# Attention projection with the bias added as three bf16 parts, and the transpose, projection and evacuation pipelines of the attention and relation stages reordered

A Trainium2 kernel in raw Bass, reviewed for correctness before it was run.

## The reference

~~~python
import numpy as np
import jax
import jax.numpy as jnp
def _softmax(x, axis=-1):
    return jax.nn.softmax(x, axis=axis)
def _gelu(x):
    return jax.nn.gelu(x, approximate=True)
def _silu(x):
    return jax.nn.silu(x)
def _sigmoid(x):
    return jax.nn.sigmoid(x)
def _layernorm(x, axis=-1, eps=1e-05):
    m = jnp.mean(x, axis=axis, keepdims=True)
    v = jnp.var(x, axis=axis, keepdims=True)
    return (x - m) / jnp.sqrt(v + eps)
def _scatter_add(tgt, idx, src, axis=0):
    return tgt.at[idx].add(src)
def _segment_sum(src, seg, n):
    return jax.ops.segment_sum(src, seg, n)
kernel_name = 'mk_gnn_resnorm_d2_gnn_r8_7038e7'
def setup_inputs(seed: int=0):
    np.random.seed(seed)
    _w = jnp.asarray
    def _rec_inputs():
        import jax
        import jax.numpy as jnp
        _gk = jax.random.key(seed)
        x = -0.000202 + 1 * jax.random.normal(jax.random.fold_in(_gk, 1), (12500, 64), jnp.float32)
        src = jax.random.randint(jax.random.fold_in(_gk, 2), (200000,), 0, 12500, jnp.int32)
        dst = jnp.minimum((12500 * jax.random.uniform(jax.random.fold_in(_gk, 3), (200000,)) ** 2.0).astype(jnp.int32), 99999)
        _o = jnp.argsort(dst, stable=True)
        src = src[_o]
        dst = dst[_o]
        edge_type_16 = jax.random.randint(jax.random.fold_in(_gk, 13), (200000,), 0, 16, jnp.int32)
        return (x, src, dst, edge_type_16)
    x, src, dst, edge_type_16 = _rec_inputs()
    def _L0_gnn_setup():
        import jax, jax.numpy as jnp
        import numpy as np
        N = 12500
        E = 100000
        D = 64
        H = 2
        F = 64
        L = 3
        SLOPE = 0.2
        def _gat_layer(x, src, dst, W, b, a, Wr):
            xl = (x @ W + b).reshape(-1, H, F)
            s = jax.nn.leaky_relu(xl[dst] + xl[src], SLOPE)
            logits = jnp.einsum('ehf,hf->eh', s, a)
            m = jax.ops.segment_max(logits, dst, num_segments=N)
            ex = jnp.exp(logits - m[dst])
            denom = jax.ops.segment_sum(ex, dst, num_segments=N)
            alpha = ex / denom[dst]
            out = jax.ops.segment_sum(xl[src] * alpha[:, :, None], dst, num_segments=N)
            out = out + (x @ Wr)[:, None, :]
            out = jax.nn.elu(out)
            return out.mean(axis=1)
        key = jax.random.key(seed)
        ks = jax.random.split(key, 6)
        x = jax.random.normal(ks[0], (N, D), dtype=jnp.float32)
        edge_index = jax.random.randint(ks[1], (2, E), 0, N, dtype=jnp.int64)
        W = jax.random.normal(ks[2], (L, D, H * F), dtype=jnp.float32) / np.sqrt(D)
        b = jnp.zeros((L, H * F), dtype=jnp.float32)
        attn = jax.random.normal(ks[3], (L, H, F), dtype=jnp.float32) / np.sqrt(F)
        Wr = jax.random.normal(ks[4], (L, D, F), dtype=jnp.float32) / np.sqrt(D)
        return {'x': x, 'edge_index': edge_index, 'W': W, 'b': b, 'attn': attn, 'Wr': Wr}
    _L0_gnn_all = _L0_gnn_setup()
    _L0_gnn_in = {k: v for k, v in _L0_gnn_all.items() if k in ('W', 'b', 'attn', 'Wr')}
    del _L0_gnn_all
    def _L1_gnn_setup():
        import jax, jax.numpy as jnp
        import numpy as np
        N_NODES = 12500
        N_EDGES = 125000
        D_IN = 64
        D_OUT = 64
        N_RELS = 16
        key = jax.random.key(seed)
        k1, k2, k3, k4, k5 = jax.random.split(key, 5)
        feat = jax.random.normal(k1, (N_NODES, D_IN), dtype=jnp.float32)
        weight = jax.random.normal(k2, (N_RELS, D_IN, D_OUT), dtype=jnp.float32) * 0.05
        src = jax.random.randint(k3, (N_EDGES,), 0, N_NODES)
        dst = jax.random.randint(k4, (N_EDGES,), 0, N_NODES)
        etypes = jax.random.randint(k5, (N_EDGES,), 0, N_RELS)
        return {'feat': feat, 'weight': weight, 'src': src, 'dst': dst, 'etypes': etypes}
    _L1_gnn_all = _L1_gnn_setup()
    _L1_gnn_in = {k: v for k, v in _L1_gnn_all.items() if k in ('weight',)}
    del _L1_gnn_all
    return {'x': x, 'src': src, 'dst': dst, 'edge_type_16': edge_type_16, 'L0_gnn_W': _L0_gnn_in['W'], 'L0_gnn_b': _L0_gnn_in['b'], 'L0_gnn_attn': _L0_gnn_in['attn'], 'L0_gnn_Wr': _L0_gnn_in['Wr'], 'L1_gnn_weight': _L1_gnn_in['weight']}
def reference(x, src, dst, edge_type_16, L0_gnn_W, L0_gnn_b, L0_gnn_attn, L0_gnn_Wr, L1_gnn_weight):
    import jax
    import jax.numpy as jnp
    def _L0_gnn_ref(x, edge_index, W, b, attn, Wr):
        import jax, jax.numpy as jnp
        import numpy as np
        N = 12500
        E = 100000
        D = 64
        H = 2
        F = 64
        L = 3
        SLOPE = 0.2
        def _gat_layer(x, src, dst, W, b, a, Wr):
            xl = (x @ W + b).reshape(-1, H, F)
            s = jax.nn.leaky_relu(xl[dst] + xl[src], SLOPE)
            logits = jnp.einsum('ehf,hf->eh', s, a)
            m = jax.ops.segment_max(logits, dst, num_segments=N)
            ex = jnp.exp(logits - m[dst])
            denom = jax.ops.segment_sum(ex, dst, num_segments=N)
            alpha = ex / denom[dst]
            out = jax.ops.segment_sum(xl[src] * alpha[:, :, None], dst, num_segments=N)
            out = out + (x @ Wr)[:, None, :]
            out = jax.nn.elu(out)
            return out.mean(axis=1)
        src, dst = (edge_index[0], edge_index[1])
        h = x
        for l in range(L):
            h = _gat_layer(h, src, dst, W[l], b[l], attn[l], Wr[l])
        return h
    def _L1_gnn_ref(feat, weight, src, dst, etypes):
        import jax, jax.numpy as jnp
        import numpy as np
        N_NODES = 12500
        N_EDGES = 125000
        D_IN = 64
        D_OUT = 64
        N_RELS = 16
        h = feat[src]
        n_rels = weight.shape[0]
        e, d_out = (h.shape[0], weight.shape[2])
        def step(m, rw):
            r, w_r = rw
            mask = jnp.where(etypes == r, 1.0, 0.0).astype(h.dtype)
            m = m + mask[:, None] * (h @ w_r)
            return (m, None)
        m0 = jnp.zeros((e, d_out), dtype=h.dtype)
        m, _ = jax.lax.scan(step, m0, (jnp.arange(n_rels), weight))
        out = jax.ops.segment_sum(m, dst, num_segments=feat.shape[0])
        return out
    edge_index = jnp.stack([src, dst])
    x = _layernorm(x + _L0_gnn_ref(x, edge_index, L0_gnn_W, L0_gnn_b, L0_gnn_attn, L0_gnn_Wr), axis=-1)
    x = _layernorm(x + _L1_gnn_ref(x, L1_gnn_weight, src, dst, edge_type_16), axis=-1)
    return x
_drawn_inputs = setup_inputs
def setup_inputs(seed=0):
    import zlib
    import numpy as np
    out = dict(_drawn_inputs(seed))
    spreads = {'L0_gnn_b': (0.0, 0.1)}
    factors = {}
    for name, (base, spread) in spreads.items():
        noise = np.random.default_rng([zlib.crc32(name.encode()), seed]).standard_normal(out[name].shape)
        drawn = base * np.exp(spread * noise) if base else spread * noise
        out[name] = jnp.asarray(drawn.astype(out[name].dtype))
    for name, factor in factors.items():
        out[name] = (out[name] * factor).astype(out[name].dtype)
    return out
~~~

## The kernel before

This version passed the check below.

Parts that the change does not touch are left out, as marked.

~~~python
from contextlib import ExitStack
import concourse.bass as bass
from concourse import mybir
ALU = mybir.AluOpType
ACT = mybir.ActivationFunctionType
F32 = mybir.dt.float32
BF16 = mybir.dt.bfloat16
I32 = mybir.dt.int32
AX_X = mybir.AxisListType.X
P = 128
NODES, EDGES, D = 12500, 200000, 64
HEADS, LAYERS, RELS = 2, 3, 16
HF = HEADS * D
WINDOWS = -(-NODES // P)
LAST = NODES - (WINDOWS - 1) * P
BINS = WINDOWS + 1
PAD_NODE = WINDOWS * P
COLS = 1565
TILES = 5
RANK_GROUPS = COLS // TILES
GROUP = 4
SLOTS = 1760
UNIT = 2
UNITS = SLOTS // UNIT
UNIT_COLS = -(-UNITS // P)
LOG_UNIT = (UNIT * P).bit_length() - 1
GROUPS = SLOTS // GROUP
SLOT_COLS = -(-SLOTS // P)
LOG_LANE = (SLOTS - 1).bit_length()
REC = 4
BIG = float(2.0 ** 100)
# ... lines 32 to 34 left out
def constants(nc, k):
    with nc.semaphore("iota_done") as iota_done, nc.semaphore("made") as made, nc.Block() as block:
# ... lines 37 to 61 left out
def order_edges(nc, k, src, dst, rel, recs, wtab_dram, wtab, node_rows_dram, dst_rows_dram):
    with ExitStack() as ctx:
        def sb(name, shape, dt):
            return ctx.enter_context(nc.sbuf_tensor(name, shape, dt))
# ... lines 66 to 79 left out
def count_edges(nc, k, o, src, dst, rel, recs, wtab_dram, wtab, node_rows_dram, dst_rows_dram):
    with ExitStack() as ctx:
        def sb(name, shape, dt):
            return ctx.enter_context(nc.sbuf_tensor(name, shape, dt))
        def sem(name):
            return ctx.enter_context(nc.semaphore(name))
# ... lines 86 to 111 left out
        ps_total = ctx.enter_context(nc.psum_tensor("ps_total", [P, BINS + 1], F32))
        ps_bad = ctx.enter_context(nc.psum_tensor("ps_bad", [P, 2], F32))
# ... lines 114 to 146 left out
        def _(dve):
# ... lines 148 to 173 left out
            nc.vector.tensor_copy(rec[:, :, 2], node_rel[:, :]).then_inc(rec_ready, 1)
            nc.vector.tensor_tensor(junk[:, 1:COLS], win[:, 1:COLS], win[:, 0:COLS - 1], ALU.subtract).then_inc(chain, 1)
            dve.wait_ge(chain, 8)
            nc.vector.tensor_scalar(junk[:, 1:COLS], junk[:, 1:COLS], 0.0, None, ALU.is_lt, ALU.add, accum_out=bad[:, 0:1]).then_inc(chain, 1)
# ... lines 178 to 180 left out
            dve.wait_ge(chain, 11)
            nc.vector.tensor_scalar(want[:, :], total[:, :], lane_start[:, 0:1], 0.0, ALU.subtract, ALU.max).then_inc(chain, 1)
            dve.wait_ge(chain, 12)
            nc.vector.scalar_tensor_tensor(out=want[:, :], in0=want[:, :], scalar=float(COLS), in1=below[:, :],
                                           op0=ALU.min, op1=ALU.subtract).then_inc(chain, 1)
            dve.wait_ge(chain, 13)
            nc.vector.tensor_scalar(want[:, :], want[:, :], 0.0, None, ALU.not_equal, ALU.add, accum_out=bad[:, 1:2]).then_inc(chain, 1)
# ... lines 188 to 195 left out
            nc.vector.scalar_tensor_tensor(out=count[:, :], in0=total[:, 1:BINS + 1], scalar=float(UNIT * P - 1), in1=total[:, 0:BINS],
                                           op0=ALU.add, op1=ALU.subtract).then_inc(chain, 1)
            dve.wait_ge(chain, 19)
            nc.vector.tensor_scalar(whole[:, :], count[:, :], LOG_UNIT, None, ALU.logical_shift_right).then_inc(chain, 1)
# ... lines 200 to 210 left out
            nc.vector.scalar_tensor_tensor(out=runs[:, :], in0=last_block[:, 1:BINS + 1], scalar=float(UNIT - 1), in1=first_block[:, 0:BINS],
                                           op0=ALU.add, op1=ALU.subtract).then_inc(chain, 1)
            dve.wait_ge(chain, 28)
            nc.vector.tensor_scalar(run_units[:, :], runs[:, :], LOG_UNIT - 7, None, ALU.logical_shift_right).then_inc(chain, 1)
# ... lines 215 to 218 left out
            dve.wait_ge(chain, 31)
            nc.vector.tensor_tensor(run_unitsf[:, :], run_unitsf[:, :], wholef[:, :], ALU.subtract).then_inc(chain, 1)
            dve.wait_ge(chain, 32)
            nc.vector.scalar_tensor_tensor(out=wholef[:, :], in0=run_unitsf[:, :], scalar=in_order[:, 0:1], in1=wholef[:, :],
                                           op0=ALU.mult, op1=ALU.add).then_inc(chain, 1)
            dve.wait_ge(chain, 33)
            nc.vector.tensor_tensor_scan(upto[:, :], k["ones"][:, 0:BINS], wholef[:, :], 0.0, ALU.mult, ALU.add).then_inc(chain, 1)
            dve.wait_ge(chain, 34)
            nc.vector.tensor_tensor(excl[:, :], upto[:, :], wholef[:, :], ALU.subtract).then_inc(chain, 1)
            dve.wait_ge(chain, 35)
            nc.vector.tensor_scalar(base[:, 0, :], excl[:, :], float(UNIT * P), None, ALU.mult).then_inc(chain, 1)
# ... lines 230 to 235 left out
def gather_runs(nc, k, o, recs, node_rows_dram, dst_rows_dram):
    with ExitStack() as ctx:
        def sb(name, shape, dt):
            return ctx.enter_context(nc.sbuf_tensor(name, shape, dt))
        def sem(name):
            return ctx.enter_context(nc.semaphore(name))
        blank, upto, excl, first_block = (o[n] for n in ("blank", "upto", "before_units", "first_block"))
        J = SLOT_COLS
# ... lines 244 to 254 left out
        ps_t = [ctx.enter_context(nc.psum_tensor(f"ps_t{i}", [P, 4 * P], F32)) for i in range(2)]
# ... lines 256 to 259 left out
        ROUNDS = -(-J // 4)
        @block.vector
        def _(dve):
            with dve.If(flag_of(nc, k, mybir.EngineType.DVE) == 1):
# ... lines 264 to 266 left out
                dve.wait_ge(chain, 2)
                nc.vector.tensor_tensor(rise[:, :], start[:, 1:BINS], start[:, 0:WINDOWS], ALU.subtract).then_inc(chain, 1)
                nc.vector.tensor_tensor(past[:, :, :], ends[:, 0:WINDOWS].unsqueeze(1).to_broadcast([P, J, WINDOWS]),
                                        k["slot_id"][:, :].unsqueeze(2).to_broadcast([P, J, WINDOWS]), ALU.is_le).then_inc(chain, 1)
                dve.wait_ge(chain, 4)
                nc.vector.tensor_reduce(w128[:, :], past[:, :, :], AX_X, ALU.add).then_inc(chain, 1)
                dve.wait_ge(chain, 5)
                nc.vector.tensor_scalar(w128[:, :], w128[:, :], float(P), None, ALU.mult).then_inc(chain, 1)
                nc.vector.tensor_tensor(past[:, :, :], past[:, :, :], rise[:, :].unsqueeze(1).to_broadcast([P, J, WINDOWS]), ALU.mult).then_inc(chain, 1)
                dve.wait_ge(chain, 7)
                nc.vector.tensor_reduce(run[:, :], past[:, :, :], AX_X, ALU.add).then_inc(chain, 1)
# ... lines 278 to 282 left out
                dve.wait_ge(gathered, 16 * 2 * J)
                nc.vector.tensor_copy(place[:, :, :], rows[:, 0, :, :]).then_inc(chain, 1)
                nc.vector.tensor_copy(code[:, :, :], rows[:, 1, :, :]).then_inc(chain, 1)
                dve.wait_ge(chain, 11)
                nc.vector.tensor_tensor(place[:, :, :], place[:, :, :], w128[:, :].unsqueeze(2).to_broadcast(wide), ALU.subtract).then_inc(chain, 1)
                dve.wait_ge(chain, 12)
                nc.vector.tensor_scalar(inside[:, :, :], place[:, :, :], float(P), None, ALU.is_lt).then_inc(chain, 1)
# ... lines 290 to 297 left out
                for r in range(ROUNDS):
                    n = min(4 * P, SLOTS - r * 4 * P)
                    slots = slice(r * 4 * P, r * 4 * P + n)
                    dve.wait_ge(turned, r + 1)
                    nc.vector.tensor_scalar(blank[:, slots, 1].bitcast(F32), ps_t[0][:, 0:n], 1.0, None, ALU.subtract).then_inc(taken, 1)
                    nc.vector.tensor_scalar(blank[:, slots, 2], ps_t[1][:, 0:n], float(PAD_NODE * RELS), None, ALU.add).then_inc(taken, 1)
                dve.wait_ge(taken, 2 * ROUNDS)
# ... lines 305 to 315 left out
        def _(pe):
            with pe.If(flag_of(nc, k, mybir.EngineType.PE) == 1):
                pe.wait_ge(fields_ready, 2)
                for r in range(ROUNDS):
                    if r:
                        pe.wait_ge(taken, 2 * r)
                    for n, field in enumerate((place, code)):
                        for j in range(r * 4, min(J, r * 4 + 4)):
                            last = nc.tensor.transpose(ps_t[n][:, (j % 4) * P:(j % 4 + 1) * P], field[:, j, :], k["ident"][:, :])
                    last.then_inc(turned, 1)
        @block.sync
        def _(sp):
# ... lines 328 to 331 left out
def scatter_records(nc, k, o, recs):
    with ExitStack() as ctx:
        def sb(name, shape, dt):
            return ctx.enter_context(nc.sbuf_tensor(name, shape, dt))
        def ps(name, shape, dt=F32):
            return ctx.enter_context(nc.psum_tensor(name, shape, dt))
        def sem(name):
            return ctx.enter_context(nc.semaphore(name))
# ... lines 340 to 376 left out
        def _(dve):
            with dve.If(flag_of(nc, k, mybir.EngineType.DVE) == 0):
# ... lines 379 to 386 left out
                def place(g, b, first):
# ... lines 388 to 391 left out
                    nc.vector.tensor_tensor(rank[:, b, :, :], ps_rank[b][:, :, :],
                                            base[:, b, :].unsqueeze(1).to_broadcast([P, TILES, BINS]), ALU.add).then_inc(step, 1)
                    nc.vector.tensor_tensor(base[:, 1 - b, :], ps_sum[b][:, :], base[:, b, :], ALU.add).then_inc(step, 1)
                    dve.wait_ge(step, s + 2)
# ... lines 396 to 440 left out
def attention_layers(nc, k, t, W, bias, attn, Wr, recs, table, wtab):
    STEPS = GROUPS
    BODY = 8
    SHARE = 2
    LOGITS, NORM, CHANGE, MESSAGE, SUM, ADD = 1, 2, 2, 3, 4, 5
    with ExitStack() as ctx:
        def sb(name, shape, dt=F32):
            return ctx.enter_context(nc.sbuf_tensor(name, shape, dt))
        def sem(name):
            return ctx.enter_context(nc.semaphore(name))
# ... lines 451 to 453 left out
        a2 = sb("a2", [P, P])
        arep = sb("arep", [P, HEADS, P], BF16)
        rec = sb("rec_in", [P, BODY, GROUP, REC], I32)
        xs = sb("xs", [P, BODY * GROUP, HF])
        hot = sb("hot_e", [P, BODY, GROUP, P])
        hotT = sb("hotT", [P, 4, GROUP * P], BF16)
        maskT = sb("maskT", [P, 2, GROUP * P], BF16)
        zl = sb("zl", [P, 4, GROUP * P])
        hs = zl[:, 2, 0:2 * P].rearrange("p (b c) -> p b c", b=2)
        hT = zl[:, 2, 2 * P:4 * P].rearrange("p (b c) -> p b c", b=2)
        wcat = xs[:, 0:3, :].rearrange("p a f -> p (a f)").rearrange("p (a f) -> p a f", a=2)
        brow = xs[0:1, 3, :]
        xl32 = zl[:, 0, :].rearrange("p (b a f) -> p b a f", b=2, a=2)
        rest = zl[:, 1, :].rearrange("p (b a f) -> p b a f", b=2, a=2)
        tmax = sb("tmax", [P, 2, 2, HEADS])
        nmb = sb("nmb", [P, BODY, 2, HEADS], BF16)
        dif = sb("dif", [P, BODY, 2, HEADS])
        corr = sb("corr", [P, BODY, 2, HEADS])
        msg = sb("msg", [P, 2, GROUP, HEADS, D + 1])
        rden = msg[:, 0, :, :, :].rearrange("p s h f -> p (s h f)")[:, 0:WINDOWS * HEADS].rearrange("p (w h) -> p w h", h=HEADS)
        ps_z = [banks[i][:, :] for i in range(2)]
        ps_l = [banks[2 + i][:, :].rearrange("p (h e) -> p h e", h=HEADS) for i in range(2)]
        ps_s = [banks[4 + i][:, 0:2 * HEADS * (D + 1)].rearrange("p (u h f) -> p u h f", u=2, h=HEADS) for i in range(2)]
        ps_d = banks[6][:, :].rearrange("p (s c) -> p s c", s=GROUP)
        ps_hot = banks[7][:, :].bitcast(BF16)[:, 0:GROUP * P]
        ps_hT = [banks[i][:, 0:P] for i in range(2)]
        ps_y = [banks[2 + i][:, 0:2 * (HF + D)].rearrange("p (a f) -> p a f", a=2) for i in range(2)]
        weights_loaded, a_ready, zeroed, cleared = sem("weights_loaded"), sem("a_ready"), sem("zeroed"), sem("cleared")
        hs_ready, hT_ps, hT_ready, y_ready = sem("hs_ready"), sem("hT_ps"), sem("hT_ready"), sem("y_ready")
        y_kept, y_split = sem("y_kept"), sem("y_split")
        xl_ready, stored, split = sem("xl_ready"), [sem("stored0"), sem("stored1")], sem("split")
        zero_row = sem("zero_row")
        rec_loaded = [sem(f"rec_loaded{i}") for i in range(BODY)]
        gathered = [sem(f"gathered{i}") for i in range(BODY)]
        gather_begun = sem("gather_begun")
        hot_ready, hotT_ps, hotT_ready = sem("hot_ready_e"), sem("hotT_ps"), sem("hotT_ready")
        z_ready, z02_ready, zl_ready, logits_ready = sem("z_ready"), sem("z02_ready"), sem("zl_ready"), sem("logits_ready")
        tile_max, nm_ready, dif_ready, max_saved = sem("tile_max"), sem("nm_ready"), sem("dif_ready"), sem("max_saved")
        mask_ready = sem("mask_ready")
        d_ready, p_ready, c_ready = sem("d_ready"), sem("p_ready"), sem("c_ready")
        msg_ready, msg_ready2 = sem("msg_ready"), sem("msg_ready2")
        s_ready, acc_done = sem("s_ready"), sem("acc_done")
        fin, elu_in, elu_exp, node_done = sem("fin"), sem("elu_in"), sem("elu_exp"), sem("node_done")
        block = ctx.enter_context(nc.Block())
        PAIRS = WINDOWS // 2
        ONE = {"skip_group_check": True}
# ... lines 500 to 519 left out
        def _(sp):
            with sp.Fori(0, LAYERS) as l:
                sp.wait_ge(node_done, l + 1)
                for a in range(2):
                    half = slice(a * D, a * D + D)
                    sp.dma_start(wcat[half, a, 0:HF], W[bass.ds(l, 1)].rearrange("l d f -> (l d) f")).then_inc(weights_loaded, 16)
                    sp.dma_start(wcat[half, a, HF:HF + D], Wr[bass.ds(l, 1)].rearrange("l d f -> (l d) f")).then_inc(weights_loaded, 16)
                sp.dma_start(brow[0:1, :], bias[bass.ds(l, 1), :]).then_inc(weights_loaded, 16)
                with nc.allow_non_contiguous_dma(reason="128 numbers, one for each lane"):
                    sp.dma_start(acol[:, 0:1], attn[bass.ds(l, 1)].rearrange("l h f -> (h f) l")).then_inc(weights_loaded, 16)
# ... lines 530 to 549 left out
        def _(pool):
            nc.gpsimd.memset(hot[0:1, 0, 0, :], 0.0).then_inc(zeroed, 1)
            pool.wait_ge(zeroed, 1)
            pool.dma_start(table[PAD_NODE:PAD_NODE + 1, :], hot[0:1, 0, 0, 0:HF]).then_inc(zero_row, 16)
            pool.wait_ge(zero_row, 16)
            with pool.Fori(0, LAYERS) as l:
                pool.wait_ge(stored[0], (l + 1) * (16 * (PAIRS // 2 + 1)))
# ... lines 557 to 572 left out
                    for i in range(0, BODY, 2):
                        gather(n * BODY, i, False)
        @block.tensor
        def _(pe):
            with pe.Fori(0, LAYERS) as l:
                def turn(j, b):
                    pe.wait_ge(hs_ready, l * PAIRS + j + 1)
                    nc.tensor.transpose(ps_hT[b], hs[:, b, :], k["ident"][:, :]).then_inc(hT_ps, 1)
                def project(j, b, first):
                    pe.wait_ge(hT_ready, l * PAIRS + j + 1)
                    if not first:
                        pe.wait_ge(y_kept, l * PAIRS + j - 1)
                    nc.tensor.matmul(ps_y[b][:, :, 0:HF], k["ones"][0:1, :],
                                     brow[0:1, :].unsqueeze(1).to_broadcast([1, 2, HF]), start=True, stop=False, **ONE)
                    nc.tensor.matmul(ps_y[b][:, :, :], hT[:, b, :], wcat[:, :, :], start=False, stop=True, **ONE).then_inc(y_ready, 1)
                pe.wait_ge(weights_loaded, l * 96 + 96)
                turn(0, 0)
                turn(1, 1)
                project(0, 0, True)
                turn(2, 0)
                project(1, 1, True)
                with pe.Fori(1, PAIRS // 2) as n:
                    turn(n * 2 + 1, 1)
                    project(n * 2, 0, False)
                    turn(n * 2 + 2, 0)
                    project(n * 2 + 1, 1, False)
                project(PAIRS - 1, 0, False)
                pe.wait_ge(a_ready, l * 4 + 4)
                values = {}
                def turn_hot(first, i, l):
                    pe.wait_ge(hot_ready, l * STEPS + first + (i + 1))
                    for s in range(GROUP):
                        last = nc.tensor.transpose(ps_hot[:, s * P:s * P + P],
                                                   hot[:, i % BODY, s, :].bitcast(BF16)[:, 1:2 * P:2], k["ident_bf"][:, :])
                    last.then_inc(hotT_ps, 1)
                def step(first, i, l):
                    g = l * STEPS + first + i
                    if stage(first, i, 0):
# ... lines 611 to 665 left out
        def _(act):
            with act.Fori(0, LAYERS) as l:
                def rows(j, b, first):
                    if not first:
                        act.wait_ge(hT_ps, l * PAIRS + j - 1)
                    nc.scalar.activation(hs[:, b, :], h[:, bass.ds(j * (2 * D), 2 * D)], ACT.Copy).then_inc(hs_ready, 1)
                def turned(j, b, first):
                    act.wait_ge(hT_ps, l * PAIRS + j + 1)
                    if not first:
                        act.wait_ge(y_ready, l * PAIRS + j - 1)
                    nc.scalar.activation(hT[:, b, :], ps_hT[b], ACT.Copy).then_inc(hT_ready, 1)
                def keep(j, b, first):
                    act.wait_ge(y_ready, l * PAIRS + j + 1)
                    if not first:
                        n = PAIRS // 2 + 1 if b == 0 else PAIRS // 2
                        act.wait_ge(stored[b], l * (16 * n) + (j // 2) * 16)
                        act.wait_ge(split, l * (3 * PAIRS + 1) + (j * 3 - 2))
                    nc.scalar.activation(xl32[:, b, :, :], ps_y[b][:, :, 0:HF], ACT.Copy).then_inc(xl_ready, 1)
                    nc.scalar.activation(h[:, bass.ds(j * (2 * D), 2 * D)].rearrange("p (a f) -> p a f", a=2),
                                         ps_y[b][:, :, HF:HF + D], ACT.Copy).then_inc(y_kept, 1)
                act.wait_ge(node_done, l + 1)
                rows(0, 0, True)
                turned(0, 0, True)
                rows(1, 1, True)
                turned(1, 1, True)
                keep(0, 0, True)
                rows(2, 0, False)
                turned(2, 0, False)
                keep(1, 1, True)
                with act.Fori(1, PAIRS // 2) as n:
                    for o, b in ((1, 1), (2, 0)):
                        rows(n * 2 + o, b, False)
                        turned(n * 2 + o, b, False)
                        keep(n * 2 + (o - 1), 1 - b, False)
                keep(PAIRS - 1, 0, False)
                def turned_hot(first, i, l):
                    act.wait_ge(hotT_ps, l * STEPS + first + (i + 1))
                    nc.scalar.activation(hotT[:, i % 4, :], ps_hot, ACT.Copy).then_inc(hotT_ready, 1)
                def step(first, i, l):
                    g = l * STEPS + first + i
                    if stage(first, i, 0):
                        act.wait_ge(z_ready, g + 1)
                        nc.scalar.activation(zl[:, i % 4, :], ps_z[i % 2], ACT.Copy, scale=0.2).then_inc(z02_ready, 1)
                        nc.scalar.activation(maskT[:, i % 2, :], hotT[:, i % 4, :], ACT.Copy, scale=BIG, bias=-BIG).then_inc(mask_ready, 1)
                    if stage(first, i, -1):
                        turned_hot(first, i + 1, l)
                    if stage(first, i, MESSAGE):
                        j = (i - MESSAGE) % BODY
                        act.wait_ge(p_ready, g - (MESSAGE - 1))
                        for s in range(SHARE, GROUP):
                            for hd in range(HEADS):
# ... lines 717 to 719 left out
                    if stage(first, i, NORM):
                        j = (i - NORM) % BODY
                        act.wait_ge(d_ready, g - (NORM - 1))
                        if later(first, i, NORM + 2):
                            act.wait_ge(s_ready, g - (NORM + 1))
                        nc.scalar.activation(msg[:, j % 2, :, :, D], ps_d[:, :, 0:HEADS], ACT.Exp).then_inc(p_ready, 1)
                    if stage(first, i, CHANGE):
                        j = (i - CHANGE) % BODY
                        act.wait_ge(dif_ready, (g - (CHANGE - 1)) * 2)
                        nc.scalar.activation(corr[:, j, :, :], dif[:, j, :, :], ACT.Exp).then_inc(c_ready, 1)
                turned_hot(0, 0, l)
                steps(act, l, step)
                act.wait_ge(elu_in, l + 1)
                low = xls[:, :].bitcast(F32)[:, 0:WINDOWS * HF]
                nc.scalar.activation(low, low, ACT.Exp).then_inc(elu_exp, 1)
        @block.vector
        def _(dve):
            nc.vector.memset(wcat[:, :, :], 0.0).then_inc(node_done, 1)
            nc.vector.memset(a2[:, :], 0.0).then_inc(cleared, 1)
            nc.vector.memset(arep[:, :, :], 0.0).then_inc(cleared, 1)
            nc.vector.memset(nmb[:, :, :], 0.0).then_inc(cleared, 1)
            dve.wait_ge(cleared, 3)
            dve.wait_ge(zero_row, 16)
            with dve.Fori(0, LAYERS) as l:
                nc.vector.memset(xls[:, WINDOWS * 3 * HF:BINS * 3 * HF], 0.0).then_inc(split, 1)
                dve.wait_ge(weights_loaded, l * 96 + 96)
                for hd in range(HEADS):
                    half = slice(hd * D, hd * D + D)
                    nc.vector.tensor_copy(a2[half, hd:hd + 1], acol[half, 0:1]).then_inc(a_ready, 1)
                    nc.vector.tensor_copy(arep[half, hd, :], acol[half, 0:1].to_broadcast([D, P])).then_inc(a_ready, 1)
                def parts(j, b):
                    hi, mid, lo = [xls[:, bass.ds(j * (6 * HF), 6 * HF)].rearrange("p (a s f) -> p a s f", a=2, s=3)[:, :, n, :] for n in range(3)]
                    dve.wait_ge(xl_ready, l * PAIRS + j + 1)
                    nc.vector.tensor_scalar(hi, xl32[:, b, :, :], 1.0, None, ALU.mult).then_inc(split, 1)
                    dve.wait_ge(split, (l * PAIRS + j) * 3 + (l + 2))
                    nc.vector.tensor_tensor(rest[:, b, :, :], xl32[:, b, :, :], hi, ALU.subtract).then_inc(y_split, 1)
                    dve.wait_ge(y_split, l * PAIRS + j + 1)
                    nc.vector.tensor_scalar(mid, rest[:, b, :, :], 1.0, None, ALU.mult).then_inc(split, 1)
                    dve.wait_ge(split, (l * PAIRS + j) * 3 + (l + 3))
                    nc.vector.tensor_tensor(lo, rest[:, b, :, :], mid, ALU.subtract).then_inc(split, 1)
                parts(0, 0)
                with dve.Fori(0, PAIRS // 2) as n:
                    parts(n * 2 + 1, 1)
# ... lines 763 to 782 left out
                def step(first, i, l):
# ... lines 784 to 799 left out
                    def change(u):
                        nm = negmax[:, bass.ds(values[LOGITS][i % 2 * 2 + u] * HEADS, HEADS)]
                        dve.wait_ge(nm_ready, done + (u + 1))
                        nc.vector.tensor_tensor(dif[:, jr, u, :], nmb[:, jr, u, :], nm, ALU.subtract).then_inc(dif_ready, 1)
                    def save(u):
                        nm = negmax[:, bass.ds(values[LOGITS][i % 2 * 2 + u] * HEADS, HEADS)]
                        dve.wait_ge(dif_ready, done + (u + 1))
                        nc.vector.tensor_scalar(nm, nmb[:, jr, u, :], 1.0, None, ALU.mult).then_inc(max_saved, 1)
                    def message():
# ... lines 809 to 812 left out
                        nc.vector.tensor_tensor(msg[:, jm % 2, 0:SHARE, :, 0:D], xs[:, slot:slot + SHARE, :].rearrange("p s (h f) -> p s h f", h=HEADS),
                                                msg[:, jm % 2, 0:SHARE, :, D:D + 1].to_broadcast([P, SHARE, HEADS, D]), ALU.mult).then_inc(msg_ready, 1)
                    def add(u, hd):
                        if u == 0 and hd == 0:
# ... lines 817 to 864 left out
                dve.wait_ge(fin, l * 7 + 2)
                nc.vector.tensor_tensor(num, num, rden[:, :, :].unsqueeze(3).to_broadcast([P, WINDOWS, HEADS, D]), ALU.mult).then_inc(fin, 1)
                dve.wait_ge(fin, l * 7 + 3)
                nc.vector.tensor_tensor(num, num, hv.unsqueeze(2).to_broadcast([P, WINDOWS, HEADS, D]), ALU.add).then_inc(fin, 1)
                dve.wait_ge(fin, l * 7 + 4)
                nc.vector.tensor_scalar(low, num, 0.0, None, ALU.min).then_inc(elu_in, 1)
# ... lines 871 to 879 left out
def load_nodes(nc, x, xt):
    with nc.semaphore("x_set") as x_set, nc.semaphore("x_loaded") as x_loaded, nc.Block() as block:
# ... lines 882 to 885 left out
        def _(sp):
            sp.wait_ge(x_set, 1)
            rows = (WINDOWS - 1) * P
            for w in range(0, WINDOWS - 1, 25):
                n = min(25, WINDOWS - 1 - w)
                sp.dma_start(xt[:, w * D:(w + n) * D].rearrange("p (w f) -> p w f", f=D),
                             x[w * P:(w + n) * P, :].rearrange("(w p) f -> p w f", p=P)).then_inc(x_loaded, 16)
            sp.dma_start(xt[0:LAST, (WINDOWS - 1) * D:WINDOWS * D], x[rows:NODES, :]).then_inc(x_loaded, 16)
            sp.wait_ge(x_loaded, 16 * 5)
def normed(nc, dve, v, sq, stat, eps_var, std, done):
# ... lines 896 to 899 left out
    dve.wait_ge(done, 3)
    nc.vector.tensor_tensor(v, v, stat[:, 0, :].unsqueeze(2).to_broadcast(wide), ALU.subtract).then_inc(done, 1)
    dve.wait_ge(done, 4)
    nc.vector.tensor_tensor(sq, v, v, ALU.mult).then_inc(done, 1)
# ... lines 904 to 909 left out
    dve.wait_ge(done, 7)
    nc.vector.tensor_tensor(v, v, stat[:, 1, :].unsqueeze(2).to_broadcast(wide), ALU.mult).then_inc(done, 1)
    dve.wait_ge(done, 8)
def node_rows(dram, tile):
# ... lines 914 to 919 left out
def residual_norm(nc, t, x):
    with (
        nc.sbuf_tensor("stat", [P, 2, WINDOWS], F32) as stat, nc.semaphore("x_set2") as x_set, nc.semaphore("x_again") as x_again,
        nc.semaphore("norm_done") as done, nc.semaphore("var_ready") as var_ready, nc.semaphore("std_ready") as std_ready,
        nc.Block() as block,
    ):
# ... lines 926 to 930 left out
        def _(sp):
            sp.wait_ge(x_set, 1)
            for rows, tile in parts:
                sp.dma_start(tile, rows).then_inc(x_again, 16)
        @block.vector
        def _(dve):
# ... lines 937 to 941 left out
        @block.scalar
        def _(act):
            act.wait_ge(var_ready, 1)
            nc.scalar.activation(stat[:, 1, :], stat[:, 1, :], ACT.Sqrt).then_inc(std_ready, 1)
def final_norm(nc, t, out):
    with (
        nc.sbuf_tensor("stat2", [P, 2, WINDOWS], F32) as stat, nc.semaphore("stored_out") as stored,
        nc.semaphore("norm_done2") as done, nc.semaphore("var_ready2") as var_ready, nc.semaphore("std_ready2") as std_ready,
        nc.Block() as block,
    ):
# ... lines 952 to 960 left out
        @block.scalar
        def _(act):
            act.wait_ge(var_ready, 1)
            nc.scalar.activation(stat[:, 1, :], stat[:, 1, :], ACT.Sqrt).then_inc(std_ready, 1)
        @block.sync
        def _(sp):
            sp.wait_ge(done, 8)
            for rows, tile in parts:
                sp.dma_start(rows, tile).then_inc(stored, 16)
            sp.wait_ge(stored, 16 * len(parts))
def relations(nc, k, t, Wrel, recs, rel_table, wtab):
    with ExitStack() as ctx:
        def sb(name, shape, dt=F32):
            return ctx.enter_context(nc.sbuf_tensor(name, shape, dt))
        def sem(name):
            return ctx.enter_context(nc.semaphore(name))
# ... lines 977 to 994 left out
        PAIRS = WINDOWS // 2
        QUADS = SLOTS // 4
# ... lines 997 to 1021 left out
        def _(pool):
            nc.gpsimd.memset(zeros[0:1, :], 0.0).then_inc(zeroed, 1)
            pool.wait_ge(zeroed, 1)
            pool.dma_start(rel_table[PAD_NODE * RELS:PAD_NODE * RELS + 1, :], zeros[0:1, :]).then_inc(zero_row, 16)
            pool.wait_ge(zero_row, 16)
            pool.wait_ge(stored[0], 32 * (PAIRS // 2 + 1))
            pool.wait_ge(stored[1], 32 * (PAIRS // 2))
# ... lines 1029 to 1033 left out
                for s in range(4):
                    slot = i % 2 * 4 + s
                    nc.gpsimd.indirect_dma_start(
                        rows[:, slot, :], None, rel_table,
                        bass.IndirectOffsetOnAxis(ap=rec[:, i, s, 2:3], axis=0)).then_inc(gathered[slot], 16)
            for i in range(4):
                gather(0, i, i < 2)
            with pool.Fori(1, QUADS // 4) as n:
                for i in range(4):
                    gather(n, i, False)
        @block.scalar
        def _(act):
            def pair(j, b, first):
                if not first:
                    act.wait_ge(hT_ps, j - 1)
                nc.scalar.activation(hs[:, b, :], h[:, bass.ds(j * (2 * D), 2 * D)], ACT.Copy).then_inc(hs_ready, 1)
                act.wait_ge(hT_ps, j + 1)
                if not first:
                    act.wait_ge(prod_ps[1], (j - 1) * 2)
                nc.scalar.activation(hT[:, b, :], ps_hT[b], ACT.Copy).then_inc(hT_ready, 1)
            def evacuate(j, b, first):
                if not first:
                    act.wait_ge(stored[b], (j // 2) * 32)
                for n in range(2):
                    act.wait_ge(prod_ps[0], j * 2 + n + 1)
                    nc.scalar.activation(prod[:, b, 0, n * 512:n * 512 + 512], banks[2 + n][:, :], ACT.Copy).then_inc(prod_ready[0], 1)
            pair(0, 0, True)
            pair(1, 1, True)
            evacuate(0, 0, True)
            pair(2, 0, False)
            evacuate(1, 1, True)
            with act.Fori(1, PAIRS // 2) as n:
                pair(n * 2 + 1, 1, False)
                evacuate(n * 2, 0, False)
                pair(n * 2 + 2, 0, False)
                evacuate(n * 2 + 1, 1, False)
            evacuate(PAIRS - 1, 0, False)
        @block.tensor
        def _(pe):
            def turn(j, b):
                pe.wait_ge(hs_ready, j + 1)
                nc.tensor.transpose(ps_hT[b], hs[:, b, :], k["ident"][:, :]).then_inc(hT_ps, 1)
            def project(j, b, first):
                pe.wait_ge(hT_ready, j + 1)
                for n in range(2):
                    for a in range(2):
                        half = slice(a * D, a * D + D)
                        if not first:
                            pe.wait_ge(prod_ready[a], j * 2 + n - 1)
                        nc.tensor.matmul(banks[2 + 2 * a + n][:, :], hT[half, b, :], wrel[half, n * 8:n * 8 + 8, :].rearrange("p r f -> p (r f)"),
                                         start=True, stop=True).then_inc(prod_ps[a], 1)
            pe.wait_ge(weights_loaded, 32)
            turn(0, 0)
            turn(1, 1)
            project(0, 0, True)
            turn(2, 0)
            project(1, 1, False)
            with pe.Fori(1, PAIRS // 2) as n:
                turn(n * 2 + 1, 1)
                project(n * 2, 0, False)
                turn(n * 2 + 2, 0)
                project(n * 2 + 1, 1, False)
            project(PAIRS - 1, 0, False)
            def tile(n, i, first):
                if i % 4 == 0:
                    pe.wait_ge(hot_ready, n * 4 + (i // 4 + 1))
                pe.wait_ge(gathered[i % 8], n * 32 + (i // 8 + 1) * 16)
                if i % 2 == 0 and not (first and i < 8):
                    pe.wait_ge(acc_done, n * 8 + (i // 2 - 3))
                nc.tensor.matmul(ps_s[i // 2 % 4], hot[:, i // 4, i % 4, :], rows[:, i % 8, :], start=(i % 2 == 0), stop=(i % 2 == 1)).then_inc(s_ready, 1)
            for i in range(16):
                tile(0, i, True)
            with pe.Fori(1, SLOTS // 16) as n:
                for i in range(16):
                    tile(n, i, False)
        @block.vector
        def _(dve):
            acc = t["acc"]
            nc.vector.memset(acc[:, 0:BINS * D], 0.0).then_inc(acc_clear, 1)
            def evacuate(j, b, first):
                if not first:
                    dve.wait_ge(stored[b], (j // 2) * 32)
# ... lines 1116 to 1152 left out
def gnn(nc, x, src, dst, rel, W, b, attn, Wr, Wrel, out):
    recs = nc.dram_tensor("recs", [P << LOG_LANE, REC], I32, kind="Internal").ap()
    wtab_dram = nc.dram_tensor("wtab_dram", [UNIT_COLS * P], I32, kind="Internal").ap()
    node_rows_dram = nc.dram_tensor("node_rows", [COLS, P], I32, kind="Internal").ap()
    dst_rows_dram = nc.dram_tensor("dst_rows", [COLS, P], I32, kind="Internal").ap()
    rel_table = nc.dram_tensor("rel_table", [PAD_NODE * RELS + 1, D], F32, kind="Internal").ap()
    table = nc.dram_tensor("table", [PAD_NODE + 1, HF], F32, kind="Internal").ap()
    with ExitStack() as ctx:
        def sb(name, shape, dt):
            return ctx.enter_context(nc.sbuf_tensor(name, shape, dt))
# ... lines 1163 to 1178 left out
        t = {
# ... lines 1180 to 1182 left out
            "banks": [ctx.enter_context(nc.psum_tensor(f"bank{i}", [P, 512], F32)) for i in range(8)],
# ... lines 1184 to 1189 left out
_INS = ["x", "src", "dst", "edge_type_16", "L0_gnn_W", "L0_gnn_b", "L0_gnn_attn", "L0_gnn_Wr", "L1_gnn_weight"]
def kernel(**inputs):
# ... lines 1192 to 1197 left out
    for name in _INS:
        a = _np.ascontiguousarray(inputs[name])
        arrays[f"in_{name}"] = a
        args.append(nc.dram_tensor(f"in_{name}", a.shape, _mybir.dt.from_np(a.dtype), kind="ExternalInput").ap())
    args.append(nc.dram_tensor("out_0", (NODES, D), F32, kind="ExternalOutput").ap())
# ... lines 1203 to 1206 left out
~~~

## The change

The attention projection added its bias with an fp32 rank-one matmul for every pair of windows. The new version splits the bias row once per layer on the Vector engine into three bf16 parts, kept in unused slots of `xs`, and adds them with three bf16 matmuls. In both the attention and the relation stages, ScalarE now copies the node rows of pair j+2 before it evacuates the product of pair j, so that TensorE's next transpose has its input earlier. The loops of both engines are rotated to fit, with the last three pairs written out after the loop.

~~~diff
--- before.py
+++ after.py
@@ -462,8 +462,10 @@
         hs = zl[:, 2, 0:2 * P].rearrange("p (b c) -> p b c", b=2)
         hT = zl[:, 2, 2 * P:4 * P].rearrange("p (b c) -> p b c", b=2)
         wcat = xs[:, 0:3, :].rearrange("p a f -> p (a f)").rearrange("p (a f) -> p a f", a=2)
         brow = xs[0:1, 3, :]
+        bias_rest = xs[0:1, 4, :]
+        bias_parts = xs[0:1, 5:7, :].rearrange("p a f -> p (a f)").bitcast(BF16)[:, 0:3 * HF].rearrange("p (s f) -> p s f", s=3)
         xl32 = zl[:, 0, :].rearrange("p (b a f) -> p b a f", b=2, a=2)
         rest = zl[:, 1, :].rearrange("p (b a f) -> p b a f", b=2, a=2)
         tmax = sb("tmax", [P, 2, 2, HEADS])
         nmb = sb("nmb", [P, BODY, 2, HEADS], BF16)
@@ -481,9 +483,9 @@
         weights_loaded, a_ready, zeroed, cleared = sem("weights_loaded"), sem("a_ready"), sem("zeroed"), sem("cleared")
         hs_ready, hT_ps, hT_ready, y_ready = sem("hs_ready"), sem("hT_ps"), sem("hT_ready"), sem("y_ready")
         y_kept, y_split = sem("y_kept"), sem("y_split")
         xl_ready, stored, split = sem("xl_ready"), [sem("stored0"), sem("stored1")], sem("split")
-        zero_row = sem("zero_row")
+        zero_row, bias_split = sem("zero_row"), sem("bias_split")
         rec_loaded = [sem(f"rec_loaded{i}") for i in range(BODY)]
         gathered = [sem(f"gathered{i}") for i in range(BODY)]
         gather_begun = sem("gather_begun")
         hot_ready, hotT_ps, hotT_ready = sem("hot_ready_e"), sem("hotT_ps"), sem("hotT_ready")
@@ -581,22 +583,26 @@
                 def project(j, b, first):
                     pe.wait_ge(hT_ready, l * PAIRS + j + 1)
                     if not first:
                         pe.wait_ge(y_kept, l * PAIRS + j - 1)
-                    nc.tensor.matmul(ps_y[b][:, :, 0:HF], k["ones"][0:1, :],
-                                     brow[0:1, :].unsqueeze(1).to_broadcast([1, 2, HF]), start=True, stop=False, **ONE)
+                    for part in range(3):
+                        nc.tensor.matmul(ps_y[b][:, :, 0:HF], k["ones_bf"][0:1, :],
+                                         bias_parts[0:1, part:part + 1, :].to_broadcast([1, 2, HF]), start=(part == 0), stop=False, **ONE)
                     nc.tensor.matmul(ps_y[b][:, :, :], hT[:, b, :], wcat[:, :, :], start=False, stop=True, **ONE).then_inc(y_ready, 1)
                 pe.wait_ge(weights_loaded, l * 96 + 96)
+                pe.wait_ge(bias_split, l * 4 + 4)
                 turn(0, 0)
                 turn(1, 1)
-                project(0, 0, True)
-                turn(2, 0)
-                project(1, 1, True)
-                with pe.Fori(1, PAIRS // 2) as n:
-                    turn(n * 2 + 1, 1)
-                    project(n * 2, 0, False)
-                    turn(n * 2 + 2, 0)
-                    project(n * 2 + 1, 1, False)
+                for j in range(2):
+                    project(j, j, True)
+                    turn(j + 2, j)
+                with pe.Fori(1, PAIRS // 2 - 1) as n:
+                    for b in range(2):
+                        project(n * 2 + b, b, False)
+                        turn(n * 2 + (b + 2), b)
+                project(PAIRS - 3, 0, False)
+                turn(PAIRS - 1, 0)
+                project(PAIRS - 2, 1, False)
                 project(PAIRS - 1, 0, False)
                 pe.wait_ge(a_ready, l * 4 + 4)
                 values = {}
                 def turn_hot(first, i, l):
@@ -687,17 +693,21 @@
                 rows(0, 0, True)
                 turned(0, 0, True)
                 rows(1, 1, True)
                 turned(1, 1, True)
-                keep(0, 0, True)
-                rows(2, 0, False)
-                turned(2, 0, False)
-                keep(1, 1, True)
-                with act.Fori(1, PAIRS // 2) as n:
-                    for o, b in ((1, 1), (2, 0)):
-                        rows(n * 2 + o, b, False)
-                        turned(n * 2 + o, b, False)
-                        keep(n * 2 + (o - 1), 1 - b, False)
+                for j in range(2):
+                    rows(j + 2, j, False)
+                    keep(j, j, True)
+                    turned(j + 2, j, False)
+                with act.Fori(1, PAIRS // 2 - 1) as n:
+                    for b in range(2):
+                        rows(n * 2 + (b + 2), b, False)
+                        keep(n * 2 + b, b, False)
+                        turned(n * 2 + (b + 2), b, False)
+                rows(PAIRS - 1, 0, False)
+                keep(PAIRS - 3, 0, False)
+                turned(PAIRS - 1, 0, False)
+                keep(PAIRS - 2, 1, False)
                 keep(PAIRS - 1, 0, False)
                 def turned_hot(first, i, l):
                     act.wait_ge(hotT_ps, l * STEPS + first + (i + 1))
                     nc.scalar.activation(hotT[:, i % 4, :], ps_hot, ACT.Copy).then_inc(hotT_ready, 1)
@@ -746,8 +756,16 @@
                 for hd in range(HEADS):
                     half = slice(hd * D, hd * D + D)
                     nc.vector.tensor_copy(a2[half, hd:hd + 1], acol[half, 0:1]).then_inc(a_ready, 1)
                     nc.vector.tensor_copy(arep[half, hd, :], acol[half, 0:1].to_broadcast([D, P])).then_inc(a_ready, 1)
+                bias_hi, bias_mid, bias_lo = [bias_parts[0:1, n, :] for n in range(3)]
+                nc.vector.tensor_copy(bias_hi, brow).then_inc(bias_split, 1)
+                dve.wait_ge(bias_split, l * 4 + 1)
+                nc.vector.tensor_tensor(bias_rest, brow, bias_hi, ALU.subtract).then_inc(bias_split, 1)
+                dve.wait_ge(bias_split, l * 4 + 2)
+                nc.vector.tensor_copy(bias_mid, bias_rest).then_inc(bias_split, 1)
+                dve.wait_ge(bias_split, l * 4 + 3)
+                nc.vector.tensor_tensor(bias_lo, bias_rest, bias_mid, ALU.subtract).then_inc(bias_split, 1)
                 def parts(j, b):
                     hi, mid, lo = [xls[:, bass.ds(j * (6 * HF), 6 * HF)].rearrange("p (a s f) -> p a s f", a=2, s=3)[:, :, n, :] for n in range(3)]
                     dve.wait_ge(xl_ready, l * PAIRS + j + 1)
                     nc.vector.tensor_scalar(hi, xl32[:, b, :, :], 1.0, None, ALU.mult).then_inc(split, 1)
@@ -1042,12 +1060,13 @@
                 for i in range(4):
                     gather(n, i, False)
         @block.scalar
         def _(act):
-            def pair(j, b, first):
+            def rows_of(j, b, first):
                 if not first:
                     act.wait_ge(hT_ps, j - 1)
                 nc.scalar.activation(hs[:, b, :], h[:, bass.ds(j * (2 * D), 2 * D)], ACT.Copy).then_inc(hs_ready, 1)
+            def turned(j, b, first):
                 act.wait_ge(hT_ps, j + 1)
                 if not first:
                     act.wait_ge(prod_ps[1], (j - 1) * 2)
                 nc.scalar.activation(hT[:, b, :], ps_hT[b], ACT.Copy).then_inc(hT_ready, 1)
@@ -1056,18 +1075,24 @@
                     act.wait_ge(stored[b], (j // 2) * 32)
                 for n in range(2):
                     act.wait_ge(prod_ps[0], j * 2 + n + 1)
                     nc.scalar.activation(prod[:, b, 0, n * 512:n * 512 + 512], banks[2 + n][:, :], ACT.Copy).then_inc(prod_ready[0], 1)
-            pair(0, 0, True)
-            pair(1, 1, True)
-            evacuate(0, 0, True)
-            pair(2, 0, False)
-            evacuate(1, 1, True)
-            with act.Fori(1, PAIRS // 2) as n:
-                pair(n * 2 + 1, 1, False)
-                evacuate(n * 2, 0, False)
-                pair(n * 2 + 2, 0, False)
-                evacuate(n * 2 + 1, 1, False)
+            for j in range(2):
+                rows_of(j, j, True)
+                turned(j, j, True)
+            for j in range(2):
+                rows_of(j + 2, j, False)
+                evacuate(j, j, True)
+                turned(j + 2, j, False)
+            with act.Fori(1, PAIRS // 2 - 1) as n:
+                for b in range(2):
+                    rows_of(n * 2 + (b + 2), b, False)
+                    evacuate(n * 2 + b, b, False)
+                    turned(n * 2 + (b + 2), b, False)
+            rows_of(PAIRS - 1, 0, False)
+            evacuate(PAIRS - 3, 0, False)
+            turned(PAIRS - 1, 0, False)
+            evacuate(PAIRS - 2, 1, False)
             evacuate(PAIRS - 1, 0, False)
         @block.tensor
         def _(pe):
             def turn(j, b):
@@ -1084,16 +1109,18 @@
                                          start=True, stop=True).then_inc(prod_ps[a], 1)
             pe.wait_ge(weights_loaded, 32)
             turn(0, 0)
             turn(1, 1)
-            project(0, 0, True)
-            turn(2, 0)
-            project(1, 1, False)
-            with pe.Fori(1, PAIRS // 2) as n:
-                turn(n * 2 + 1, 1)
-                project(n * 2, 0, False)
-                turn(n * 2 + 2, 0)
-                project(n * 2 + 1, 1, False)
+            for j in range(2):
+                project(j, j, j == 0)
+                turn(j + 2, j)
+            with pe.Fori(1, PAIRS // 2 - 1) as n:
+                for b in range(2):
+                    project(n * 2 + b, b, False)
+                    turn(n * 2 + (b + 2), b)
+            project(PAIRS - 3, 0, False)
+            turn(PAIRS - 1, 0)
+            project(PAIRS - 2, 1, False)
             project(PAIRS - 1, 0, False)
             def tile(n, i, first):
                 if i % 4 == 0:
                     pe.wait_ge(hot_ready, n * 4 + (i // 4 + 1))
~~~

## The check

The check is the build for the chip, then a run in the instruction-level simulator with its race detector on. The run must end, and the outputs must be finite and agree with the reference within bounds. The ways it can end:

A. it passes
B. a data race: two accesses to the same memory (SBUF, PSUM or DRAM) that nothing orders, a PSUM bank conflict among them
C. a semaphore race: a wait that different increments can meet, or an increment or clear that is not ordered with a wait and can change what the wait sees
D. deadlock or hang: instructions wait on each other for ever, whether the build finds the cycle, the simulator stops, or the run times out
E. NaN or inf turns up in an output or on the way
F. wrong values: finite, but they differ from the reference by more than the check allows
G. a read of memory that was never written or still holds another tile's data, or an access out of bounds
H. the build refuses the kernel: no space, an operand or instruction that the hardware rules do not allow, or a check of the builder such as low-precision accumulation
I. the chip stops the program with an error

## The review, before the run

Constants: WINDOWS = 98, PAIRS = 49, PAIRS // 2 = 24. The new `Fori(1, PAIRS // 2 - 1)` runs n = 1..22.

**Coverage.**
- PE: the head gives turns 0..3 and projects 0, 1. The loop gives projects 2..45 and turns 4..47. The tail is project 46, turn 48, project 47, project 48. This is the same PE order as before, in both stages.
- ACT: rows and turned cover 0..3, 4..47 and 48. `keep`/`evacuate` cover 0, 1, then 2..45, then 46, 47, 48. Every semaphore gets its old total.

**`hs` reuse, attention.** In `rows`, `act.wait_ge(hT_ps, l * PAIRS + j - 1)` has the `l * PAIRS` term, so it holds in every layer. `rows(j)` also still follows `turned(j-1)`, which waits for `l * PAIRS + j`. That means turn j-1, and so turn j-2 (the reader of this buffer), is done. Safe.

**`hT` reuse.** `turned(j)` waits for `y_ready` at `l * PAIRS + j - 1`, so project j-2 is done. In relations, `prod_ps[1] >= (j - 1) * 2` is exactly project j-2 complete.

**`ps_hT` banks.** Turn j+2 follows project j on PE, and project j waited for `hT_ready` of `turned(j)`. The ACT read of that bank is finished.

**`ps_y` and the relation product banks.** `y_kept >= l * PAIRS + j - 1` means keep j-2 is done. `prod_ready[a] >= j * 2 + n - 1` is evacuation n of pair j-1. `project(j, j, j == 0)` keeps that wait for pair 1.

**Deadlock.** `rows(2)` needs turn 0. `keep(0)` needs project 0, which needs `turned(0)` and the bias. Turn 2 needs `rows(2)`, already issued. `turned(2)` needs turn 2. `rows(3)`, `keep(1)` and `turned(3)` repeat the pattern. In relations, project 1 needs `evacuate(0)`, which precedes `turned(2)`. There is no cycle. The DVE bias chain waits only on `weights_loaded` and itself, and comes before `parts(0, 0)`.

**`h`.** `rows(j+2)` reads other columns than `keep(j)` writes.

**`bias_split`.** There are four increments per layer. DVE waits at `l*4+1`, `+2`, `+3` and PE at `l*4+4`. Each same-engine read after write is separated by a wait.

**`xs` aliasing.** `wcat` is slots 0..2, `brow` is slot 3, `bias_rest` is slot 4, and the parts use 384 of the 512 bf16 values in slots 5 and 6. They are disjoint.
- Gathers of this layer overwrite the slots only after `stored[0]` reaches 25 × 16 per layer. The last of those is pair 48, stored after the last project, so after all bias matmuls and the DVE reads before them.
- In the next layer DVE writes only after `weights_loaded`, which SP starts after `node_done`. Slots 4 and 5 are read by DVE's messages and slot 6 by ACT's, and these come back to DVE through PE's sums. This is the ordering slots 0..3 already relied on.

**Accumulation.** Only `part == 0` has `start`. It clears the bank's bits and sets the 256 bias columns. The next two parts add. The fp32 matmul adds there and overwrites the 128 columns still clear. The Trainium skill's PSUM page gives this rule for matmuls without the first flag.

**Numerics.** Three bf16 parts hold the fp32 bias nearly exactly. The products with one are exact and PSUM is fp32.

**Dtypes and shapes.** fp32 minus bf16 with fp32 or bf16 output already occurs in `parts`, and an fp32-to-bf16 `tensor_copy` fills `arep`. The bitcast view is contiguous, and all 384 values are written before being read.

**Least trust.** `k["ones_bf"][0:1, :]` comes from `constants`, which is not shown. It must exist with 128 columns. `scatter_records` adds a per-bin sum on all lanes (`ps_sum`), which makes such a matrix likely, but no visible line proves it. A missing key or narrow tile would stop the build.

A 0.90, B 0.02, C 0.01, D 0.01, E 0.005, F 0.015, G 0.01, H 0.025, I 0.005.

Forecast: A

## The result

The version passed the check.

## Why

**The PE program changed order nowhere.** Before the change it was t0 t1 p0 t2 p1, then for n = 1..23 t(2n+1) p(2n) t(2n+2) p(2n+1), then p48, with t for turn and p for project. After it, the head ends at t3, n = 1..22 gives p2 t4 p3 t5 up to p45 t47, and the tail is p46 t48 p47 p48. These are the same sequence. With the old bound of `PAIRS // 2` left on PE alone, PE would have reached turn 49 in layer 0. That turn waits for `hs_ready` at 50, but ACT supplies only 49 in that layer, so the run would hang.

**The ACT program changed by one swap per pair.** The old order was keep(j), rows(j+2), turned(j+2). The new one is rows(j+2), keep(j), turned(j+2), and `evacuate` replaces keep in the relation stage.

**`hs`.** `act.wait_ge(hT_ps, l * PAIRS + j - 1)` in `rows` has the layer term and holds in every layer. `turned(j-2)` also comes earlier on ACT and has waited for `hT_ps` at `l * PAIRS + j - 1`. That count means the turn which reads this half is done. With `rows` ahead of that `turned`, the wait in `rows` itself would still protect the buffer.

**Relation banks.** Every pair uses the same four product banks, so `pe.wait_ge(prod_ready[a], j * 2 + n - 1)` must also apply to pair 1. `project(j, j, j == 0)` keeps it. Copying the attention call's `True` for both pairs would let pair 1 overwrite pair 0's unread products.

**No cycle.** In the relation stage project j+1 needs evacuation j, which ACT issues before `turned(j+2)`; in the attention stage it needs `keep(j-1)`, one pair earlier. Had evacuation j been placed behind `turned(j+3)`, ACT would wait there for project j+1, and project j+1 would wait for an evacuation further down ACT's own list.

**Bias parts.** DVE makes four increments of `bias_split` per layer, with a wait between each dependent pair, and PE waits for `l * 4 + 4`. A wait of 4 without the layer term would already be met in layers 1 and 2, so PE could read parts before they were rewritten.

**Slots 4 to 6 of `xs`.** DVE writes them after `weights_loaded`, which follows the previous layer's `node_done`. Gathers wait for `stored[0]` at 25 × 16 per layer. Its last store, pair 48, follows the last project.

**Accumulation.** `start=(part == 0)` opens the group once. Parts two and three add to the 256 bias columns. The fp32 matmul then adds there and overwrites the other 128 columns. With `start=True` on every part, only the lowest part would remain, and the bias, drawn with spread 0.1, would be all but lost.

**Not settled.** Part of the orderings (the stores, the gathers, DVE's half of the relation evacuation) and the definition of `ones_bf` lie in lines left out above. For those the pass is the evidence, not a reading of the code. Whether the new order is faster is not run.

## On a chip

A run on the chip is not shown, so any gain in time and the chip's own rounding of the three bf16 passes and the fp32 matmul remain open. The accumulation does not depend on stale PSUM state, since its first matmul carries the first flag; this rests on the code and on the Trainium skill's PSUM page.

## The review in hindsight

The forecast was right. What decided it was listing both engines' programs for 49 pairs and finding the PE order unchanged and every semaphore total kept. With that, the swap of the row copy with the evacuation (`rows` with `keep`, `rows_of` with `evacuate`) was the only new ordering risk outside the bias.

On `hs` the review named the wait in `rows`, which has the layer term, and went on to find what else protects the buffer. It credited `turned(j-1)`; the earlier `turned(j-2)` already suffices, so the margin is one step wider than stated.

Two places were thinner than the rest. The deadlock argument was worked through the head and then extended by pattern, without the relation stage's rule that evacuation j must precede `turned(j+3)`. The claim that messages on slots 4 to 6 "come back to DVE through PE's sums" rested on lines left out above. Its doubt about `ones_bf` was fair, since no visible line defines it, and the pass answers it.

## What to carry to other kernels

When a software pipeline is rotated, write out each engine's full instruction order before and after, including the head and tail; the real change may be a single swap, and that swap needs checking first. A wait inside a layer loop whose count lacks the layer term, on a semaphore that keeps counting across layers, may hold nothing back after the first layer, so look for another wait that covers the later ones, and add the term if there is none. When the matmul that opens a group is split into several that add into the same output, only the first may carry the start flag, and in the bank and quadrants it covers, columns not written since are overwritten, not added to, by the next matmul that writes them.
